# A change to a kernel

A Trainium2 kernel in raw Bass. Each change is traced through the code before it is run; then its result is given, and at the end why.

## The inputs

The reference program's inputs, by name, type and shape:

~~~text
x: float32 [1, 128, 256]
ctx_1024: float32 [1, 12544, 256]
mask_BxSxS2_bf0: bool [1, 128, 12544]
L0_xattn_Wq: float32 [256, 256]
L0_xattn_bq: float32 [256]
L0_xattn_Wk: float32 [256, 256]
L0_xattn_bk: float32 [256]
L0_xattn_Wv: float32 [256, 256]
L0_xattn_bv: float32 [256]
L0_attn_Wqvk: float32 [256, 768]
L0_attn_Wo: float32 [256, 256]
L0_ffn_w_gate: float32 [768, 256]
L0_ffn_w_up: float32 [768, 256]
L0_ffn_w_down: float32 [256, 768]
~~~

## The kernel

This version passes the check below. Parts that the changes do not touch are left out, as marked.

~~~python
import concourse.bass as bass
from concourse import mybir
from contextlib import ExitStack
H = 16
HD = 16
D = H * HD
Q = 128
SK = 12544
F = 768
P = 128
DC = D // P
KT = SK // P
T = 7
NB = KT // T
BK = T * P
HK = BK // 2
HT = H // DC
PR = H // 2
SLOTS = 3
STRIDE = SLOTS + 1
SR = 96
VW = HD + 1
TILE_ROWS = P // 4
PAIR_ROWS = P // 2
MAX_ROWS = (32, 96)
NG = H // 2
PIECES = 4
UP = (6, 8)
GROUPS = [range(g + w * UP[0], g + UP[0] + w * UP[1]) for g in range(0, T * PR, sum(UP)) for w in range(2)]
UNITS = len(GROUPS)
SLOTS_P = 4
V_TILES = [range(t, min(t + 2, T)) for t in range(0, T, 2)]
NV = len(V_TILES)
PROJECTIONS = (("k", 0, 0), None, ("v", 0), None, ("k", 0, 1), None, ("v", 1), None,
               ("k", 1, 0), None, ("v", 2), None, ("k", 1, 1), None, ("v", 3), None)
ROOT_GUESS = 1597463007.0
LEAST = -3.0e38
MAGIC = 12582912.0
TILE_PARTS = (slice(0, 1), slice(1, 3), slice(3, 6))
EPS = 1e-5
BIG = -float(2 ** 60)
BLOCK = 32
FT = F // P
FH = F // 2
LAG = NG // 2
PREPARE_SLOT = 5
WARM_FIRST = 12
WARM_OPEN = 6
WARM_FOLD = 23
WARM_PASS = 5
WARM_SELF = (0, 0, 0, 1)
WARM = (14, 10, 7, 8, 9, 17, 6, 2)
def perceiver_layer(nc: bass.Bass, x_d, ctx_d, maskn_d, maskt_d, wqn_d, wqr_d, bqn_d, bqr_d, wk_d, bk_d, wv_d, bv_d,
                    wqvk_d, wo_d, wgate_d, wup_d, wdown_d, eye_d, headmask_d, pairmask_d, causal_d, out_d):
    f32, f32r, bf16 = mybir.dt.float32, mybir.dt.float32r, mybir.dt.bfloat16
    i32, u8 = mybir.dt.int32, mybir.dt.uint8
    ALU, ACT, AX = mybir.AluOpType, mybir.ActivationFunctionType, mybir.AxisListType
    k_hi_d = nc.dram_tensor("k_hi_scratch", [NB, DC, P, BK], f32, kind="Internal").ap()
    k_lo_d = nc.dram_tensor("k_lo_scratch", [NB, DC, P, BK], f32, kind="Internal").ap()
    v_d = nc.dram_tensor("v_scratch", [NB, P, T * H * VW], f32, kind="Internal").ap()
    with ExitStack() as stack_of_contexts:
        enter = stack_of_contexts.enter_context
        def sb(name, shape, dt=f32):
            return enter(nc.sbuf_tensor(name, shape, dt))
        def sem(name):
            return enter(nc.semaphore(name))
        early = sb("early", [P, 2 * DC * BK + 3 * BK + 2 * T * H * VW])
        ctx_t = early[:, 0:DC * BK]
        staged = early[:, DC * BK:DC * BK + BK].bitcast(bf16).rearrange("p (b h k) -> p b h k", b=2, h=2)
        running_at, o2 = DC * BK + BK, DC * BK + BK + H * HK // 2
        running = early[:, running_at:o2].bitcast(bf16).rearrange("p (h k) -> p h k", h=H)
        v_new = early[:, o2:o2 + 2 * T * H * VW].rearrange("p (b t h w) -> p b t h w", b=2, t=T, h=H)
        WN = 3 * DC * F
        w_raw = early[:, 0:WN]
        late = early[:, WN:WN + 4096]
        ctx_bufs = (ctx_t, sb("ctx_b", [P, DC * BK])[:, :])
        k_hi = sb("k_hi", [P, 2, DC, BK], f32r)
        k_lo = sb("k_lo", [P, DC, BK], f32r)
        k_stack = sb("k_stack", [P, 2, PR, BK], f32r)
        ctx_parts = k_stack[:, 1, :, :].rearrange("p (b c l) k -> p b c l k", b=2, c=2)
        ctx_hi, ctx_lo = ctx_parts[:, :, 0], ctx_parts[:, :, 1]
        middle = sb("middle", [P, 4 * 8 * Q])
        mask_all = middle[:, 0:SK // 4].bitcast(i32)
        wq_rest = middle[:, SK // 4:SK // 4 + DC * PR * P - FT * D]
        probs = [area[:, n * UP[0] * 2 * Q:(UP[0] + n * UP[1]) * 2 * Q] for area in (middle, late) for n in range(2)]
        v_in = sb("v_in", [P, 2 * T * H * VW])
        v_ring = v_in[:, :].rearrange("p (b t h w) -> p b t h w", b=2, t=T, h=H)
# ... lines 88 to 118 left out
        row_max, run_max = block_max[:, :, 2], block_max[:, :, 3]
        peak = sb("peak", [P, 2])
        stats = sb("stats", [P, 24])
        small = sb("small", [P, 16])
        parity_mask = sb("parity_mask", [P, 2])
        magic = sb("magic", [P, 3])
# ... lines 125 to 129 left out
        ps_a = enter(nc.psum_tensor("ps_a", [P, 7, 512], f32))
        ps_k = enter(nc.psum_tensor("ps_k", [P, 512], f32))
        ps_v = ps_a[:, 6, :]
        UNIT_BANK = (0, UP[0] // 2)
# ... lines 134 to 145 left out
        lo_stored = [sem(f"lo_stored{m}") for m in range(DC)]
        v_stored = [sem(f"v_stored{i}") for i in range(2)]
        stack_in = [sem(f"stack_in{i}") for i in range(2)]
        v_back = [sem(f"v_back{i}") for i in range(2)]
        out_stored = sem("out_stored")
        consts_set, row_mask_clear, wq_spread = (sem(n) for n in ("consts_set", "row_mask_clear", "wq_spread"))
        ctx_hi_ready, ctx_split, w_split = sem("ctx_hi_ready"), sem("ctx_split"), sem("w_split")
        high_chunk, low_context = sem("high_chunk"), sem("low_context")
        shared_scored = sem("shared_scored")
        max_copied, run_taken = sem("max_copied"), sem("run_taken")
        k_projected, v_projected, v_evacuated = (sem(n) for n in ("k_projected", "v_projected", "v_evacuated"))
        hi_ready, lo_ready = sem("hi_ready"), sem("lo_ready")
        max_scored, max_taken = sem("max_scored"), sem("max_taken")
        row_max_ready, max_rows_ready = sem("row_max_ready"), sem("max_rows_ready")
        first_rows_set, second_rows_set = sem("first_rows_set"), sem("second_rows_set")
        scored, exp_done, prob_slots_free = (sem(n) for n in ("scored", "exp_done", "prob_slots_free"))
        q_ready, q_projected, q_copied, q_spread = sem("q_ready"), sem("q_projected"), sem("q_copied"), sem("q_spread")
        normed, transposed, transposed_copied = sem("normed"), sem("transposed"), sem("transposed_copied")
        flag_asked, flag_summed, flag_ready = sem("flag_asked"), sem("flag_summed"), sem("flag_ready")
        sums_copied, sums_turned = sem("sums_copied"), sem("sums_turned")
        weights_ready = sem("weights_ready")
        q2_projected, k2_projected, v2_projected, q2_copied, k2_copied, v2_copied = (
            sem(n) for n in ("q2_projected", "k2_projected", "v2_projected", "q2_copied", "k2_copied", "v2_copied"))
        self_scored, self_max_ready, self_lowered, self_exp, self_attended, self_copied, self_turned = (
            sem(n) for n in ("self_scored", "self_max_ready", "self_lowered", "self_exp", "self_attended",
                              "self_copied", "self_turned"))
        variance_ready, root_ready = sem("variance_ready"), sem("root_ready")
        wv_ready, wv_turned, wv_copied, wo_done = sem("wv_ready"), sem("wv_turned"), sem("wv_copied"), sem("wo_done")
        peak_ready, peak_spread = sem("peak_ready"), sem("peak_spread")
        ffn_projected, gate_ready, sig_ready = sem("ffn_projected"), sem("gate_ready"), sem("sig_ready")
        up_scale_ready, up_shifted, up_clipped, up_unshifted, both_scales_ready, up_scaled = (
            sem(n) for n in ("up_scale_ready", "up_shifted", "up_clipped", "up_unshifted", "both_scales_ready", "up_scaled"))
        rows_rounded, gate_scale_ready, gate_shifted = sem("rows_rounded"), sem("gate_scale_ready"), sem("gate_shifted")
        last_scale_ready, part_shifted, part_ready, down_done, result_ready = (
            sem(n) for n in ("last_scale_ready", "part_shifted", "part_ready", "down_done", "result_ready"))
        dve_steps = sem("dve_steps")
        s_probs_t = middle[:, H * Q:2 * H * Q].rearrange("p (j n q) -> p j n q", j=4, n=4)
        w_blocks = w_raw.rearrange("p (n b) -> p n b", b=BLOCK)
        ffn_wt = w_raw[:, DC * F:].rearrange("p (w c o) -> p w c o", w=2, c=DC)
        down_wt = down_w[:, :].rearrange("p (t o) -> p t o", t=FT)
        q2_split = late[:, 0:2 * D].rearrange("p (e m q) -> p e m q", e=2, m=DC)
        k2_t = late[:, H * Q:H * Q + DC * Q].rearrange("p (m k) -> p m k", m=DC)
        v2_sb = late[:, 2304:2304 + H * VW].rearrange("p (h w) -> p h w", h=H)
        sums_sb = late[:, 2688:3200]
        up_q, gate_q = late[:, 0:F], late[:, F:2 * F]
        sig = late[:, 2 * F:3 * F]
        qr = v_in[:, 0:PR * Q].rearrange("p (a q) -> p a q", a=PR)
        qh = v_in[:, PR * Q:2 * PR * Q].rearrange("p (a q) -> p a q", a=PR)
        hidden = late[:, 3 * F:4 * F]
        def wq_rows(c, first, end):
            at, end = (c * PR + first) * P, (c * PR + end) * P
            return down_w[:, at:end] if at < FT * D else wq_rest[:, at - FT * D:end - FT * D]
        def group_heads(u):
            m, e, n = u // 4, u // 2 % 2, u % 2
            rows = ((2, 3), (0, 1)) if n == 0 else ((0, 1), (2, 3))
            return [[(j, m * HT + 2 * j + e) for j in part] for part in rows]
        def copied_rows(u):
            return running[:, 2 * (u ^ 1):2 * (u ^ 1) + 2, :]
        def pair_scores(u, w):
            bank = w * (2 + 2 * (u % 2))
            return ps_a[:, bank:bank + 2, 0:HK]
        def cell(u, k, ab):
            if UP[u % 2] == 8:
                return 2 * ab + k // 4, k % 4
            if ab == 0:
                return (1, k) if k < 2 else (0, k - 2)
            return (2, k) if k < 4 else (1, k - 2)
        def max_rows(ab, part):
            row, a = MAX_ROWS[ab], part * PR // 2
            return (q_stack[row:row + 1, a:a + PR // 2, ab, :],
                    ps_a[row:row + 1, 3 + 2 * part:5 + 2 * part, :].rearrange("p n (a b q) -> p (n a) b q", a=2, b=2)[:, :, ab, :])
        def scored_in(slot):
            u = slot // 2
            return (1, u + LAG) if u < LAG else (0, u - LAG)
        block = enter(nc.Block())
        @block.sync
        def _(sp):
            sp.dma_start(x0[:], x_d).then_inc(x_in, 16)
            sp.dma_start(eye[:], eye_d).then_inc(eye_in, 16)
            sp.dma_start(ctx_t, ctx_d[0]).then_inc(ctx_in[0], 16)
            sp.dma_start(w_kv[:, 0:DC * D], wk_d.rearrange("p c n -> p (c n)")).then_inc(wk_in, 16)
            sp.dma_start(w_kv[:, DC * D:], wv_d.rearrange("p c n -> p (c n)")).then_inc(wv_in, 16)
            sp.dma_start(wqn[:], wqn_d).then_inc(wqn_in, 16)
            sp.dma_start(bqn[:], bqn_d).then_inc(bq_in, 16)
            sp.dma_start(head_mask[:], headmask_d).then_inc(masks_in, 16)
# ... lines 231 to 245 left out
            def load(s, par):
                sp.wait_ge(ctx_split, (s - 1) * PIECES)
                sp.dma_start(ctx_bufs[par], ctx_d[s]).then_inc(ctx_in[par], 16)
            def store_keys(s, par, m):
                sp.wait_ge(hi_ready, (s * DC + m + 1) * 2)
                sp.dma_start(k_hi_d[s, m], k_hi[:, par, m, :].bitcast(f32)).then_inc(hi_stored[par][m], 16)
                sp.wait_ge(lo_ready, (s * DC + m + 1) * 2)
                sp.dma_start(k_lo_d[s, m], k_lo[:, m, :].bitcast(f32)).then_inc(lo_stored[m], 16)
            def store_values(s, par):
                sp.wait_ge(v_evacuated, s * NV + NV)
                sp.dma_start(v_d[s], v_new[:, par].rearrange("p t h w -> p (t h w)")).then_inc(v_stored[par], 16)
# ... lines 257 to 263 left out
            def load_keys(b, par):
                for m in range(DC):
                    for slot in range(1, STRIDE):
                        src = (k_lo_d if slot == 2 else k_hi_d)[b, m]
                        sp.dma_start(k_stack[slot::STRIDE, par, m * PR // 2:(m + 1) * PR // 2, :].bitcast(f32),
                                     src.rearrange("(p r) k -> r p k", r=2 * HD)).then_inc(stack_in[par], 16)
            def load_values(b, par):
                sp.dma_start(v_in[:, par * T * H * VW:(par + 1) * T * H * VW], v_d[b]).then_inc(v_back[par], 16)
            def wait_keys_stored(b):
                for m in range(DC):
                    sp.wait_ge(hi_stored[b][m], 16)
                    sp.wait_ge(lo_stored[m], 16 * (b + 1))
# ... lines 276 to 310 left out
        def _(pool):
            fills = ((zeros_b[:], 0.0),
                     (v_new.rearrange("p b t h w -> p (b t h) w")[:, :, HD:VW], 1.0),
                     (ones_c[:], 1.0), (magic[:, 0:1], MAGIC), (magic[:, 1:2], -MAGIC), (magic[:, 2:3], EPS),
                     (k_stack[:, 0, 0:PR // 2, :].bitcast(f32), 1.0),
                     (k_stack[:, 0, PR // 2:, :].bitcast(f32), 1.0))
# ... lines 317 to 319 left out
            def split_context(s, par, first):
                for n in range(PIECES):
                    pool.wait_ge(ctx_hi_ready, s * PIECES + n + 1)
                    if not first:
                        pool.wait_ge(run_taken, (s - 2) * NG + LAG + 2 * n)
                    c, half = n // 2, slice(n % 2 * HK, (n % 2 + 1) * HK)
                    nc.gpsimd.tensor_tensor(ctx_lo[:, par, c, half], ctx_bufs[par][:, c * BK:(c + 1) * BK][:, half],
                                            ctx_hi[:, par, c, half].bitcast(f32), ALU.subtract).then_inc(ctx_split, 1)
            def load_rows(s, par, first):
                if not first:
                    pool.wait_ge(mask_in[par], (s - par) * 8)
                    pool.wait_ge(max_scored, (s - 1) * NG)
                pool.dma_start(mask_b[:, par, :], maskn_d[s].bitcast(u8)).then_inc(mask_in[par], 16)
            pool.wait_ge(high_chunk, 1)
            nc.gpsimd.tensor_tensor(ctx_lo[:, 0, 0, :], ctx_t[:, 0:BK], ctx_hi[:, 0, 0, :].bitcast(f32),
                                    ALU.subtract).then_inc(ctx_split, PIECES)
            pool.wait_ge(ctx_split, PIECES)
            for n, (fill, value) in enumerate(fills[-2:]):
# ... lines 338 to 373 left out
        def _(act):
            def high_context(s, par):
                act.wait_ge(ctx_in[par], (s - par) * 8 + 16)
                nc.scalar.copy(ctx_hi[:, par].rearrange("p c k -> p (c k)"), ctx_bufs[par]).then_inc(ctx_hi_ready, PIECES)
            def high_piece(s, par, n):
                c, half = n // 2, slice(n % 2 * HK, (n % 2 + 1) * HK)
                act.wait_ge(ctx_in[par], (s - par) * 8 + 16)
                nc.scalar.copy(ctx_hi[:, par, c, half], ctx_bufs[par][:, c * BK:(c + 1) * BK][:, half]).then_inc(ctx_hi_ready, 1)
# ... lines 382 to 395 left out
            def evacuate_keys(s, par, m, n, first):
                act.wait_ge(k_projected, (s * DC + m) * 2 + n + 1)
                if not first and n == 0:
                    act.wait_ge(hi_stored[par][m], (s - par) * 8)
                nc.scalar.activation(k_hi[:, par, m, n * HK:(n + 1) * HK], ps_k[:, 0:HK], ACT.Identity,
                                     bias=bk[:, m:m + 1]).then_inc(hi_ready, 1)
            def evacuate_values(s, par, k):
                act.wait_ge(v_projected, s * NV + k + 1)
                tiles = V_TILES[k]
                nc.scalar.copy(v_new[:, par, tiles[0]:tiles[-1] + 1, :, 0:HD],
                               ps_v[:, 0:len(tiles) * D].rearrange("p (t h d) -> p t h d", t=len(tiles), h=H)
                               ).then_inc(v_evacuated, 1)
            def copy_scores(s, u):
                act.wait_ge(max_scored, s * NG + u + 1)
                if isinstance(s, int) and s == 0:
                    nc.scalar.copy(copied_rows(u), pair_scores(u, 0)).then_inc(run_taken, 1)
                else:
                    act.wait_ge(run_taken, s * NG + u - 1)
                    nc.scalar.copy(staged[:, u % 2], pair_scores(u, 0)).then_inc(max_copied, 1)
# ... lines 415 to 454 left out
                act.wait_ge(max_rows_ready, 2 * part + 2)
                nc.scalar.mul(*max_rows(0, part), 1.0).then_inc(first_rows_set, 1)
            for par in range(2):
                act.wait_ge(v_stored[par], 16 * NB // 2)
            with act.Fori(0, NB // 2) as i:
                for u in range(2 * UNITS):
                    n = i * 2 * UNITS + u
                    act.wait_ge(scored, n + 1)
                    act.wait_ge(prob_slots_free, n + 1)
                    width = len(GROUPS[u % UNITS]) * 2 * Q
                    nc.scalar.activation(probs[u % SLOTS_P][:, 0:width],
                                         ps_a[:, UNIT_BANK[u % 2]:UNIT_BANK[u % 2] + UP[u % 2] // 2, :].rearrange("p a n -> p (a n)"),
                                         ACT.Exp).then_inc(exp_done, 1)
            def root(nth):
                act.wait_ge(variance_ready, nth)
                nc.scalar.activation(small[:, 2:3], stats[:, 9:10], ACT.Sqrt, bias=magic[:, 2:3]).then_inc(root_ready, 1)
            nc.scalar.activation(stats[:, 20:21], magic[:, 0:1], ACT.Sqrt)
            root(1)
            nc.scalar.activation(stats[:, 21:22], magic[:, 1:2], ACT.Exp)
            act.wait_ge(k2_projected, 1)
            nc.scalar.copy(k2_t.rearrange("p m k -> p (m k)"), ps_v[:, 0:D]).then_inc(k2_copied, 1)
            act.wait_ge(v2_projected, 1)
            nc.scalar.copy(v2_sb[:, :, 0:HD], ps_a[:, 5, 0:D].rearrange("p (h d) -> p h d", h=H)).then_inc(v2_copied, 1)
            for j in range(4):
                act.wait_ge(self_lowered, j + 1)
                nc.scalar.activation(s_probs_t[:, j].rearrange("p n q -> p (n q)"), flipped_banks[j], ACT.Exp,
                                     scale=1.0 / D ** 0.5).then_inc(self_exp, 1)
            nc.scalar.activation(stats[:, 22:23], magic[:, 0:1], ACT.Sqrt)
            root(2)
            nc.scalar.activation(stats[:, 23:24], magic[:, 0:1], ACT.Sigmoid)
            act.wait_ge(transposed, 3)
            nc.scalar.copy(xt[:, :, :].rearrange("p c q -> p (c q)"), ps_k[:, 0:D]).then_inc(transposed_copied, 1)
            act.wait_ge(gate_scale_ready, 1)
            nc.scalar.activation(gate_q[:, FH:F], ps_a[:, 3, 0:FH], ACT.Identity, bias=magic[:, 0:1],
                                 scale=small[:, 9:10]).then_inc(gate_shifted, 1)
            act.wait_ge(gate_ready, 1)
            nc.scalar.activation(sig, gate_q, ACT.Sigmoid).then_inc(sig_ready, 1)
            act.wait_ge(up_scale_ready, 1)
            nc.scalar.activation(up_q.rearrange("p (n f) -> p n f", n=2), ps_a[:, 0:2, 0:FH], ACT.Identity,
                                 bias=magic[:, 0:1], scale=small[:, 13:14]).then_inc(up_shifted, 1)
            act.wait_ge(up_clipped, 1)
            nc.scalar.activation(up_q, up_q, ACT.Identity, bias=magic[:, 1:2]).then_inc(up_unshifted, 1)
            act.wait_ge(up_unshifted, 1)
            act.wait_ge(both_scales_ready, 1)
            nc.scalar.activation(up_q, up_q, ACT.Copy, scale=small[:, 14:15]).then_inc(up_scaled, 1)
            act.wait_ge(last_scale_ready, 1)
            for part in TILE_PARTS[1:]:
                columns = hidden[:, part.start * Q:part.stop * Q]
                nc.scalar.activation(columns, columns, ACT.Identity, bias=magic[:, 0:1],
                                     scale=small[:, 9:10]).then_inc(part_shifted, 1)
            act.wait_ge(result_ready, 1)
            act.dma_start(out_d, x3[:]).then_inc(out_stored, 16)
        @block.vector
        def _(dve):
            steps = [0]
            def link(instruction):
                steps[0] += 1
                instruction.then_inc(dve_steps, 1)
                dve.wait_ge(dve_steps, steps[0])
            def layernorm(src):
                link(nc.vector.bn_stats(stats[:, 0:6], src))
                link(nc.vector.bn_aggr(stats[:, 8:10], stats[:, 0:6]))
                link(nc.vector.tensor_scalar(small[:, 0:1], stats[:, 9:10], 1e-5, None, ALU.add))
                nc.vector.tensor_scalar(small[:, 1:2], small[:, 0:1], -0.5, None, ALU.mult)
                link(nc.vector.tensor_scalar(small[:, 2:3].bitcast(i32), small[:, 0:1].bitcast(i32), -0.5, ROOT_GUESS,
                                             ALU.mult, ALU.add))
                for n in range(3):
                    y, better = small[:, 2 + n:3 + n], small[:, 3 + n:4 + n]
                    link(nc.vector.tensor_scalar(small[:, 6:7], y, y, small[:, 1:2], ALU.mult, ALU.mult))
                    link(nc.vector.tensor_scalar(better, small[:, 6:7], 1.5, y, ALU.add, ALU.mult))
                return nc.vector.tensor_scalar(xn[:], src, stats[:, 8:9], small[:, 5:6], ALU.subtract, ALU.mult)
            def layernorm_by_root(nth, src):
                link(nc.vector.bn_stats(stats[:, 0:6], src))
                nc.vector.bn_aggr(stats[:, 8:10], stats[:, 0:6]).then_inc(variance_ready, 1)
                dve.wait_ge(variance_ready, nth)
                nc.vector.tensor_scalar(small[:, 1:2], stats[:, 9:10], EPS, -0.5, ALU.add, ALU.mult)
                dve.wait_ge(root_ready, nth)
                link(nc.vector.reciprocal(small[:, 3:4], small[:, 2:3]))
                link(nc.vector.tensor_scalar(small[:, 6:7], small[:, 3:4], small[:, 3:4], small[:, 1:2], ALU.mult, ALU.mult))
                link(nc.vector.tensor_scalar(small[:, 5:6], small[:, 6:7], 1.5, small[:, 3:4], ALU.add, ALU.mult))
                return nc.vector.tensor_scalar(xn[:], src, stats[:, 8:9], small[:, 5:6], ALU.subtract, ALU.mult)
            def copy_turned(nth, psum):
                dve.wait_ge(transposed, nth)
                nc.vector.tensor_copy(xt[:, :, :].rearrange("p c q -> p (c q)"), psum).then_inc(transposed_copied, 1)
# ... lines 539 to 543 left out
            nc.vector.tensor_tensor(ctx_lo[:, 0, 1, :], ctx_t[:, BK:2 * BK], ctx_hi[:, 0, 1, :].bitcast(f32),
                                    ALU.subtract).then_inc(low_context, 1)
            for part in range(2):
                dve.wait_ge(w_high, part + 1)
                nc.vector.tensor_tensor(w_lo[:, part].rearrange("p c n -> p (c n)"), w_kv[:, part * DC * D:(part + 1) * DC * D],
                                        w_hi[:, part].rearrange("p c n -> p (c n)").bitcast(f32),
                                        ALU.subtract).then_inc(w_split, 1)
            dve.wait_ge(bq_in, 16)
            dve.wait_ge(masks_in, 32)
            def low_keys(s, par, m, n):
                half = slice(n * HK, (n + 1) * HK)
                dve.wait_ge(hi_ready, (s * DC + m) * 2 + n + 1)
                if n == 0 and not (isinstance(s, int) and s == 0):
                    dve.wait_ge(lo_stored[m], s * 16)
                nc.vector.scalar_tensor_tensor(k_lo[:, m, half], ps_k[:, 0:HK], bk[:, m:m + 1],
                                               k_hi[:, par, m, half].bitcast(f32), ALU.add,
                                               ALU.subtract).then_inc(lo_ready, 1)
            link(nc.vector.tensor_reduce(parity_mask[:], head_mask[:, :].rearrange("p (j e) -> p e j", e=2), AX.X, ALU.max))
            dve.wait_ge(q_projected, 1)
            for m in range(DC):
# ... lines 564 to 570 left out
            dve.wait_ge(mask_all_in, 16)
            nc.vector.tensor_reduce(flag_f[:], mask_all, AX.X, ALU.max).then_inc(flag_asked, 1)
            dve.wait_ge(rows_in, 16 * 2 * STRIDE)
            link(nc.vector.tensor_scalar(bqr[:], bqr[:], HD ** -0.5, None, ALU.mult))
            dve.wait_ge(flag_summed, 1)
            nc.vector.tensor_scalar(flag_i[0:1, 0:1], ps_a[0:1, 3, 0:1], 0.0, None, ALU.is_gt).then_inc(flag_ready, 1)
            low_keys(0, 0, 0, 1)
            dve.wait_ge(q_projected, 2)
            link(nc.vector.tensor_tensor(row_mask[:, 4:6], row_mask[:, 0:4:2], row_mask[:, 1:4:2], ALU.add))
            link(nc.vector.tensor_scalar(row_mask[:, 5:6], row_mask[:, 5:6], -2.0, None, ALU.mult))
            link(nc.vector.tensor_tensor(row_mask[:, 4:5], row_mask[:, 4:5], row_mask[:, 5:6], ALU.add))
            nc.vector.scalar_tensor_tensor(qr, ps_a[:, 4:6, :].rearrange("p a (b q) -> p (a b) q", q=Q), HD ** -0.5,
                                           bqr[:].unsqueeze(2).to_broadcast([P, PR, Q]), ALU.mult,
                                           ALU.add).then_inc(q_copied, 1)
            def maximum(s, par, u):
                known = isinstance(s, int)
                dve.wait_ge(max_scored, s * NG + u + 1)
                nc.vector.tensor_reduce(block_max[:, 2 * u:2 * u + 2, par], pair_scores(u, 1), AX.X, ALU.max).then_inc(max_taken, 1)
                if not (known and s == 0):
                    if u % LAG == 0:
                        dve.wait_ge(run_taken, (s - 1) * NG + LAG + u)
                    dve.wait_ge(max_copied, (s - 1) * NG + u + 1)
                    nc.vector.tensor_tensor(copied_rows(u), copied_rows(u), staged[:, u % 2], ALU.max).then_inc(run_taken, 1)
            def fold_block_maxima(s, par):
                dve.wait_ge(max_taken, s * NG + NG)
                dve.wait_ge(row_max_ready, s + 1)
                nc.vector.tensor_tensor(row_max, row_max, block_max[:, :, par], ALU.max).then_inc(row_max_ready, 1)
            def step(s, par, slots=range(0, H, 2)):
                for slot in slots:
                    work = PROJECTIONS[slot]
                    if work[0] == "k":
                        low_keys(s, par, work[1], work[2])
                    of_last, u = scored_in(slot)
                    maximum(s - of_last, (1 - par) if of_last else par, u)
                    if u == NG - 1:
                        fold_block_maxima(s - 1, 1 - par)
# ... lines 607 to 617 left out
            while width >= HK // 16:
                link(nc.vector.tensor_tensor(running[:, :, 0:width], running[:, :, 0:width], running[:, :, width:2 * width],
                                             ALU.max))
                width //= 2
            link(nc.vector.tensor_reduce(run_max, running[:, :, 0:2 * width], AX.X, ALU.max))
            nc.vector.tensor_reduce(neg_max[:], block_max[:, :, :], AX.X, ALU.max,
                                    negate=True).then_inc(row_max_ready, 1)
            dve.wait_ge(q_spread, 8)
            for part in range(2):
                dve.wait_ge(max_rows_ready, 2 * part + 2)
                nc.vector.tensor_scalar(*max_rows(1, part), 1.0, None, ALU.mult).then_inc(second_rows_set, 1)
            dve.wait_ge(ffn_w_in, 48)
            scale_b = w_scale[:, :].unsqueeze(2).to_broadcast([P, WN // BLOCK, BLOCK])
            rec_b = w_rec[:, :].unsqueeze(2).to_broadcast([P, WN // BLOCK, BLOCK])
            link(nc.vector.tensor_reduce(w_scale[:], w_blocks, AX.X, ALU.max, apply_absolute_value=True))
            link(nc.vector.tensor_scalar(w_scale[:], w_scale[:], 1.0 / 7.0, 1e-12, ALU.mult, ALU.max))
            link(nc.vector.reciprocal(w_rec[:], w_scale[:]))
            link(nc.vector.tensor_tensor(w_blocks, w_blocks, rec_b, ALU.mult))
            link(nc.vector.tensor_scalar(w_raw, w_raw, MAGIC, MAGIC, ALU.add, ALU.subtract))
            link(nc.vector.tensor_scalar(w_raw, w_raw, 7.0, -8.0, ALU.min, ALU.max))
            link(nc.vector.tensor_tensor(w_blocks, w_blocks, scale_b, ALU.mult))
            link(nc.vector.transpose(down_w[:], w_raw[:, 2 * DC * F:]))
# ... lines 640 to 660 left out
            for j in range(4):
                dve.wait_ge(self_scored, 1)
                nc.vector.tensor_reduce(self_max[:, 4 * j:4 * j + 4], ps_a[:, j, :].rearrange("p (n k) -> p n k", n=4),
                                        AX.X, ALU.max, negate=True).then_inc(self_max_ready, 1)
            for half in range(2):
                dve.wait_ge(self_attended, half + 1)
# ... lines 667 to 680 left out
            link(nc.vector.tensor_tensor(x2[:], ps_x[:, 0:D], x1[:], ALU.add))
            def ask_peak(views):
                for n, view in enumerate(views):
                    last = nc.vector.tensor_reduce(peak[:, n:n + 1], view, AX.X, ALU.max, apply_absolute_value=True)
                last.then_inc(peak_ready, 1)
            def scales(nth, count, at):
                dve.wait_ge(peak_spread, nth)
                link(nc.vector.tensor_reduce(small[:, at:at + 1], ps_x[:, 0:count * P], AX.X, ALU.max))
                link(nc.vector.tensor_scalar(small[:, at:at + 1], small[:, at:at + 1], 1.0 / 32767.0, 1e-12,
                                             ALU.mult, ALU.max))
                return nc.vector.reciprocal(small[:, at + 1:at + 2], small[:, at:at + 1])
            def shift_up(dst, src, at):
                return nc.vector.tensor_scalar(dst, src, small[:, at + 1:at + 2], MAGIC, ALU.mult, ALU.add)
            def limit(dst):
                return nc.vector.tensor_scalar(dst, dst, MAGIC + 32767.0, MAGIC - 32768.0, ALU.min, ALU.max)
            layernorm_by_root(2, x2[:]).then_inc(normed, 1)
            dve.wait_ge(normed, 3)
            ask_peak([xn[:]])
            link(scales(1, 1, 8))
            dve.wait_ge(transposed_copied, 3)
            turned_rows = xt[:, :, :].rearrange("p c q -> p (c q)")
            link(shift_up(turned_rows, turned_rows, 8))
            link(limit(turned_rows))
            nc.vector.tensor_scalar(turned_rows, turned_rows, MAGIC, small[:, 8:9], ALU.subtract, ALU.mult).then_inc(rows_rounded, 1)
            up_ps, gate_ps = ps_a[:, 0:2, 0:FH], ps_a[:, 2:4, 0:FH]
            for n in range(2):
                dve.wait_ge(ffn_projected, n + 1)
                last = nc.vector.tensor_reduce(peak[:, n:n + 1], gate_ps[:, n, :], AX.X, ALU.max, apply_absolute_value=True)
            last.then_inc(peak_ready, 1)
            scales(2, 2, 8).then_inc(gate_scale_ready, 1)
            dve.wait_ge(gate_scale_ready, 1)
            link(shift_up(gate_q[:, 0:FH], gate_ps[:, 0, :], 8))
            dve.wait_ge(gate_shifted, 1)
            link(limit(gate_q))
            nc.vector.tensor_scalar(gate_q, gate_q, MAGIC, small[:, 8:9], ALU.subtract, ALU.mult).then_inc(gate_ready, 1)
            dve.wait_ge(ffn_projected, 4)
            ask_peak([up_ps[:, n, :] for n in range(2)])
            dve.wait_ge(sig_ready, 1)
            link(nc.vector.tensor_scalar(sig, sig, 65535.0 / 65536.0, MAGIC / 65536.0, ALU.min, ALU.add))
            scales(3, 2, 12).then_inc(up_scale_ready, 1)
            link(nc.vector.scalar_tensor_tensor(hidden, sig, MAGIC / 65536.0, gate_q, ALU.subtract, ALU.mult))
            ask_peak([hidden])
            dve.wait_ge(up_shifted, 1)
            limit(up_q).then_inc(up_clipped, 1)
            link(scales(4, 1, 8))
            nc.vector.tensor_scalar(small[:, 14:15], small[:, 8:9], small[:, 12:13], None, ALU.mult).then_inc(both_scales_ready, 1)
            link(shift_up(hidden, hidden, 8))
            link(limit(hidden))
            dve.wait_ge(up_scaled, 1)
            link(nc.vector.scalar_tensor_tensor(hidden, hidden, MAGIC, up_q, ALU.subtract, ALU.mult))
            ask_peak([hidden])
            scales(5, 1, 8).then_inc(last_scale_ready, 1)
            dve.wait_ge(last_scale_ready, 1)
            for n, part in enumerate(TILE_PARTS):
                at = slice(part.start * Q, part.stop * Q)
                columns = hidden[:, at]
                if n == 0:
                    link(shift_up(columns, columns, 8))
                else:
                    dve.wait_ge(part_shifted, n)
                link(limit(columns))
                nc.vector.tensor_scalar(columns, columns, MAGIC, None, ALU.subtract).then_inc(part_ready, 1)
            dve.wait_ge(down_done, 1)
            nc.vector.scalar_tensor_tensor(x3[:], ps_k[:, 0:D], small[:, 8:9], x2[:], ALU.mult, ALU.add).then_inc(result_ready, 1)
        @block.tensor
        def _(pe):
            part_pairs = ((w_hi, ctx_hi), (w_hi, ctx_lo), (w_lo, ctx_hi))
            terms = [(w, part, c) for w, part in part_pairs for c in range(DC)]
            def project_keys(s, par, m, n):
                if not (isinstance(s, int) and s == 0 and m == 0 and n == 0):
                    pe.wait_ge(lo_ready, (s * DC + m) * 2 + n)
                for k, (w, part, c) in enumerate(terms):
                    last = nc.tensor.matmul(ps_k[:, 0:HK], w[:, 0, c, m * P:(m + 1) * P],
                                            part[:, par, c, n * HK:(n + 1) * HK], start=(k == 0), stop=(k == len(terms) - 1))
                last.then_inc(k_projected, 1)
            def project_values(s, par, k):
                if not (isinstance(s, int) and s == 0 and k == 0):
                    pe.wait_ge(v_evacuated, s * NV + k)
                for n, t in enumerate(V_TILES[k]):
                    for j, (w, part, c) in enumerate(terms):
                        last = nc.tensor.matmul(ps_v[:, n * D:(n + 1) * D], part[:, par, c, t * P:(t + 1) * P],
                                                w[:, 1, c, :], start=(j == 0), stop=(j == len(terms) - 1))
                last.then_inc(v_projected, 1)
            def project(s, par, slot):
                work = PROJECTIONS[slot]
                if work is None:
                    return
                if work[0] == "k":
                    project_keys(s, par, *work[1:])
                else:
                    project_values(s, par, work[1])
            def score_for_max(s, par, u, masked):
                m, n = u // 4, u % 2
                if u % LAG == 0:
                    pe.wait_ge(hi_ready, (s * DC + m + 1) * 2)
                if isinstance(s, int) and s * NG + u == 1:
                    pe.wait_ge(q_copied, 1)
# ... lines 778 to 788 left out
                for w, part in enumerate(group_heads(u)):
                    for at, (j, head) in enumerate(part):
                        rows = slice(j * TILE_ROWS, (j + 1) * TILE_ROWS)
                        outs.append(pair_scores(u, w)[:, at, :])
                        last = nc.tensor.matmul(outs[-1], q_pair[rows, head % 2, m, :], k_hi[rows, par, m, keys],
                                                start=True, stop=not masked, skip_group_check=True)
# ... lines 795 to 799 left out
            def keep_clock(bank, count):
                for _ in range(count):
                    nc.tensor.matmul(bank, zeros_b[:, 0:P], zeros_b[:], start=True, stop=True)
# ... lines 803 to 835 left out
            def attend(masked):
                pe.wait_ge(q_ready, 1)
                pe.wait_ge(eyes_set, 3)
                def slots(s, par, which):
                    for slot in which:
                        project(s, par, slot)
                        of_last, u = scored_in(slot)
                        score_for_max(s - of_last, (1 - par) if of_last else par, u, masked)
                def step(s, par):
                    pe.wait_ge(ctx_split, (s + 1) * PIECES)
                    slots(s, par, range(0, H, 2))
# ... lines 847 to 856 left out
                pe.wait_ge(v_evacuated, NB * NV)
                columns = [head for u in range(NG) for _, head in group_heads(u)[1]]
                for h in range(H):
                    last = nc.tensor.matmul(ps_a[MAX_ROWS[h % 2]:MAX_ROWS[h % 2] + 1, 3 + h // 4, (h % 4) * Q:(h % 4 + 1) * Q], neg_max[:, columns.index(h):columns.index(h) + 1], eye_b[:],
                                            start=True, stop=True)
                    if h % 4 == 3:
# ... lines 863 to 867 left out
                def score(b_par, u, shared, opening=False):
                    base = UNIT_BANK[u % 2]
                    if masked:
                        places = [(cell(u, k, ab), g // PR) for k, g in enumerate(GROUPS[u]) for ab in range(2)]
                        for (bank, at), t in places:
                            nc.tensor.matmul(ps_a[:, base + bank, at * Q:(at + 1) * Q], big_eye[:],
                                             mask_b[:, b_par, t * P:(t + 1) * P], start=(at == 0), stop=False,
                                             skip_group_check=True)
                    for k, g in enumerate(GROUPS[u]):
# ... lines 877 to 880 left out
                        for ab in range(2):
                            bank, at = cell(u, k, ab)
                            if UP[u % 2] == 6 and (k, ab) == (4, 1):
                                pe.wait_ge(shared_scored, shared)
                            half = slice(ab * PAIR_ROWS, (ab + 1) * PAIR_ROWS)
                            last = nc.tensor.matmul(ps_a[:, base + bank, at * Q:(at + 1) * Q],
                                                    k_stack[half, b_par, a, t * P:(t + 1) * P], q_stack[half, a, ab, :],
                                                    start=not masked, stop=True, skip_group_check=True)
# ... lines 889 to 891 left out
                def add_up(b_par, u, slot):
                    for k in range(2 * len(GROUPS[u])):
                        t, h = divmod(2 * GROUPS[u][0] + k, H)
                        j, c = h % 4, h // 4
                        bank, at = cell(u, k // 2, k % 2)
                        col = bank * 4 + at
                        last = nc.tensor.matmul(attended[32 * j:32 * j + VW, c * Q:(c + 1) * Q], v_ring[:, b_par, t, h, :],
                                                probs[slot][:, col * Q:(col + 1) * Q], start=False, stop=False,
                                                skip_group_check=True)
                    last.then_inc(prob_slots_free, 1)
                def arrive(b, par):
                    pe.wait_ge(stack_in[par], (b - par) * 48 + 96)
                    if masked:
                        pe.wait_ge(mask_t_in[par], (b - par) * 8 + 16)
# ... lines 906 to 932 left out
            def finish():
# ... lines 934 to 937 left out
                def turn_rows(nth):
                    pe.wait_ge(normed, nth)
                    for c in range(DC):
                        last = nc.tensor.transpose(ps_k[:, c * Q:(c + 1) * Q], xn[:, c * P:(c + 1) * P], eye[:])
                    last.then_inc(transposed, 1)
                for j in range(4):
                    nc.tensor.matmul(ps_a[:, j, :], big_eye[:], causal_b[:, :].unsqueeze(1).to_broadcast([P, 4, Q]),
                                     start=True, stop=False, skip_group_check=True)
                keep_clock(ps_v, WARM[0])
                turn_rows(2)
                pe.wait_ge(transposed_copied, 2)
                pe.wait_ge(attn_w_in, 32)
                def project_rows(out, at):
                    for c in range(DC):
                        last = nc.tensor.matmul(out, wqvk[:, c, at:at + P], xt[:, c, :], start=(c == 0), stop=(c == DC - 1))
                    return last
                for m in range(DC):
# ... lines 955 to 962 left out
                def self_scores(banks, flipped):
                    for m in range(DC):
                        for e in range(2):
                            for j in range(4):
                                rows = slice(j * TILE_ROWS, (j + 1) * TILE_ROWS)
                                q, keys = q2_split[rows, e, m, :], k2_t[rows, m, :]
                                n = 2 * m + e
                                last = nc.tensor.matmul(banks[j][:, n * Q:(n + 1) * Q], keys if flipped else q, q if flipped else keys,
                                                        start=False, stop=not flipped, skip_group_check=True)
                    return last
                def causal_terms(js):
                    for j in js:
                        nc.tensor.matmul(flipped_banks[j], causal_b[:], big_eye[:].unsqueeze(1).to_broadcast([P, 4, Q]),
                                         start=True, stop=False, skip_group_check=True)
# ... lines 977 to 983 left out
                def lower(j):
                    pe.wait_ge(self_max_ready, j + 1)
                    for n in range(4):
                        at = 4 * j + n
                        last = nc.tensor.matmul(flipped_banks[j][:, n * Q:(n + 1) * Q], self_max[:, at:at + 1].to_broadcast([P, P]),
                                                eye_b[:], start=False, stop=True, skip_group_check=True)
                    last.then_inc(self_lowered, 1)
                def attend_self(j):
                    pe.wait_ge(self_exp, j + 1)
                    for n in range(4):
                        h = n // 2 * HT + 2 * j + n % 2
                        last = nc.tensor.matmul(ps_a[32 * n:32 * n + VW, j // 2, j * Q:(j + 1) * Q], v2_sb[:, h, :], s_probs_t[:, j, n, :],
                                                start=True, stop=True, skip_group_check=True)
                    return last
# ... lines 998 to 1004 left out
                for j in range(4):
                    pe.wait_ge(self_copied, j // 2 + 1)
                    last = nc.tensor.transpose(ps_x[:, j * P:(j + 1) * P], sums_sb[:, j * P:(j + 1) * P], eye[:])
                    if j % 2:
                        last.then_inc(self_turned, 1)
                keep_clock(ps_v, WARM[7])
                pe.wait_ge(wv_ready, 1)
                for c in range(DC):
# ... lines 1013 to 1018 left out
                def spread_peaks(nth, count):
                    pe.wait_ge(peak_ready, nth)
                    for n in range(count):
                        last = nc.tensor.matmul(ps_x[:, n * P:(n + 1) * P], peak[:, n:n + 1].to_broadcast([P, P]), eye[:],
                                                start=True, stop=True)
                    last.then_inc(peak_spread, 1)
                keep_clock(ps_v, WARM[1])
                turn_rows(3)
                spread_peaks(1, 1)
                keep_clock(ps_v, WARM[2])
                pe.wait_ge(weights_ready, 1)
                pe.wait_ge(rows_rounded, 1)
                for w in (1, 0):
                    for t in range(FT):
# ... lines 1033 to 1038 left out
                        if t % 3 == 2:
                            last.then_inc(ffn_projected, 1)
                keep_clock(ps_v, WARM[3])
                spread_peaks(3, 2)
                keep_clock(ps_v, WARM[4])
                spread_peaks(4, 1)
                keep_clock(ps_v, WARM[5])
                spread_peaks(5, 1)
                keep_clock(ps_v, WARM[6])
                for n, part in enumerate(TILE_PARTS):
                    pe.wait_ge(part_ready, n + 1)
                    for t in range(part.start, part.stop):
                        last = nc.tensor.matmul(ps_k[:, 0:D], hidden[:, t * Q:(t + 1) * Q], down_wt[:, t, :], start=(t == 0), stop=(t == FT - 1))
                last.then_inc(down_done, 1)
            for masked in (False, True):
# ... lines 1054 to 1056 left out
def kernel(x, ctx_1024, mask_BxSxS2_bf0, L0_xattn_Wq, L0_xattn_bq, L0_xattn_Wk, L0_xattn_bk, L0_xattn_Wv, L0_xattn_bv,
# ... lines 1058 to 1061 left out
    def chunks(w):
        return np.ascontiguousarray(np.asarray(w).reshape(-1, P, np.asarray(w).shape[1]).transpose(1, 0, 2))
    def squares(w):
        n_out, n_in = np.asarray(w).shape
        w = np.asarray(w).reshape(n_out // 32, 32, n_in // P, P // 32, 32)
        return w.transpose(3, 1, 2, 0, 4).reshape(P, n_in // P * n_out)
    def words(a):
        return np.ascontiguousarray(a).view(np.int32)
# ... lines 1070 to 1072 left out
    arrays = {
# ... lines 1074 to 1083 left out
        "wv": chunks(np.asarray(L0_xattn_Wv).T),
        "bv": np.broadcast_to(np.asarray(L0_xattn_bv)[None, :], (P, D)),
        "wqvk": chunks(L0_attn_Wqvk),
        "wo": chunks(L0_attn_Wo),
# ... lines 1088 to 1090 left out
        "eye": np.eye(P, dtype=np.float32),
        "headmask": (rows[:, None] // HD == np.arange(HT)[None, :]).astype(np.float32),
        "pairmask": (rows[:SR, None] % 32 // HD == np.arange(2)[None, :]).astype(np.float32),
        "causal": (rows[None, :] > rows[:, None]).astype(np.float32),
    }
    nc = bacc.Bacc("TRN2", target_bir_lowering=False, num_devices=1)
    inputs, args = {}, []
    for name, a in arrays.items():
        a = np.ascontiguousarray(a)
        inputs[f"in_{name}"] = a
        args.append(nc.dram_tensor(f"in_{name}", a.shape, mybir.dt.from_np(a.dtype), kind="ExternalInput").ap())
    out = nc.dram_tensor("out", (Q, D), mybir.dt.float32, kind="ExternalOutput").ap()
# ... lines 1103 to 1106 left out
~~~

## The check

Each version is built for the chip and then run in the instruction-level simulator with its race detector on. The run must end, and the outputs must be finite and agree with the reference within bounds. A version can fail by a data race, a semaphore race, a deadlock, NaN or inf, wrong values, a read of memory that it has not written, or a refusal by the build. The simulator fills memory that was never written with NaN and refuses most reads of bytes that still belong to an earlier tile.

## Change 1, to the kernel above

~~~diff
--- before.py
+++ after.py
@@ -49,7 +49,7 @@
 WARM_FOLD = 23
 WARM_PASS = 5
 WARM_SELF = (0, 0, 0, 1)
-WARM = (14, 10, 7, 8, 9, 17, 6, 2)
+WARM = (14, 10, 7, 8, 9, 13, 6, 2)
 def perceiver_layer(nc: bass.Bass, x_d, ctx_d, maskn_d, maskt_d, wqn_d, wqr_d, bqn_d, bqr_d, wk_d, bk_d, wv_d, bv_d,
                     wqvk_d, wo_d, wgate_d, wup_d, wdown_d, eye_d, headmask_d, pairmask_d, causal_d, out_d):
     f32, f32r, bf16 = mybir.dt.float32, mybir.dt.float32r, mybir.dt.bfloat16
@@ -178,6 +178,7 @@
         rows_rounded, gate_scale_ready, gate_shifted = sem("rows_rounded"), sem("gate_scale_ready"), sem("gate_shifted")
         last_scale_ready, part_shifted, part_ready, down_done, result_ready = (
             sem(n) for n in ("last_scale_ready", "part_shifted", "part_ready", "down_done", "result_ready"))
+        gate_size_ready, signs_taken, signs_ready = sem("gate_size_ready"), sem("signs_taken"), sem("signs_ready")
         dve_steps = sem("dve_steps")
         s_probs_t = middle[:, H * Q:2 * H * Q].rearrange("p (j n q) -> p j n q", j=4, n=4)
         w_blocks = w_raw.rearrange("p (n b) -> p n b", b=BLOCK)
@@ -192,6 +193,8 @@
         qr = v_in[:, 0:PR * Q].rearrange("p (a q) -> p a q", a=PR)
         qh = v_in[:, PR * Q:2 * PR * Q].rearrange("p (a q) -> p a q", a=PR)
         hidden = late[:, 3 * F:4 * F]
+        gate_size = middle[:, 0:F]
+        gate_sign, up_sign = (middle[:, F + n * FH:F + (n + 1) * FH].bitcast(bf16) for n in range(2))
         def wq_rows(c, first, end):
             at, end = (c * PR + first) * P, (c * PR + end) * P
             return down_w[:, at:end] if at < FT * D else wq_rest[:, at - FT * D:end - FT * D]
@@ -487,8 +490,12 @@
             act.wait_ge(gate_scale_ready, 1)
             nc.scalar.activation(gate_q[:, FH:F], ps_a[:, 3, 0:FH], ACT.Identity, bias=magic[:, 0:1],
                                  scale=small[:, 9:10]).then_inc(gate_shifted, 1)
+            nc.scalar.activation(gate_sign.rearrange("p (n f) -> p n f", n=2), ps_a[:, 2:4, 0:FH], ACT.Sign).then_inc(signs_taken, 1)
             act.wait_ge(gate_ready, 1)
             nc.scalar.activation(sig, gate_q, ACT.Sigmoid).then_inc(sig_ready, 1)
+            nc.scalar.activation(gate_size, gate_q, ACT.Abs).then_inc(gate_size_ready, 1)
+            act.wait_ge(ffn_projected, 4)
+            nc.scalar.activation(up_sign.rearrange("p (n f) -> p n f", n=2), ps_a[:, 0:2, 0:FH], ACT.Sign).then_inc(signs_taken, 1)
             act.wait_ge(up_scale_ready, 1)
             nc.scalar.activation(up_q.rearrange("p (n f) -> p n f", n=2), ps_a[:, 0:2, 0:FH], ACT.Identity,
                                  bias=magic[:, 0:1], scale=small[:, 13:14]).then_inc(up_shifted, 1)
@@ -496,7 +503,7 @@
             nc.scalar.activation(up_q, up_q, ACT.Identity, bias=magic[:, 1:2]).then_inc(up_unshifted, 1)
             act.wait_ge(up_unshifted, 1)
             act.wait_ge(both_scales_ready, 1)
-            nc.scalar.activation(up_q, up_q, ACT.Copy, scale=small[:, 14:15]).then_inc(up_scaled, 1)
+            nc.scalar.activation(up_q, up_q, ACT.Abs, scale=small[:, 14:15]).then_inc(up_scaled, 1)
             act.wait_ge(last_scale_ready, 1)
             for part in TILE_PARTS[1:]:
                 columns = hidden[:, part.start * Q:part.stop * Q]
@@ -717,18 +724,20 @@
             ask_peak([up_ps[:, n, :] for n in range(2)])
             dve.wait_ge(sig_ready, 1)
             link(nc.vector.tensor_scalar(sig, sig, 65535.0 / 65536.0, MAGIC / 65536.0, ALU.min, ALU.add))
+            link(nc.vector.tensor_scalar(sig, sig, MAGIC / 65536.0, None, ALU.subtract))
             scales(3, 2, 12).then_inc(up_scale_ready, 1)
-            link(nc.vector.scalar_tensor_tensor(hidden, sig, MAGIC / 65536.0, gate_q, ALU.subtract, ALU.mult))
-            ask_peak([hidden])
+            dve.wait_ge(gate_size_ready, 1)
+            nc.vector.tensor_tensor_reduce(hidden, sig, gate_size, 1.0, 0.0, ALU.mult, ALU.max, peak[:, 0:1]).then_inc(peak_ready, 1)
             dve.wait_ge(up_shifted, 1)
             limit(up_q).then_inc(up_clipped, 1)
             link(scales(4, 1, 8))
             nc.vector.tensor_scalar(small[:, 14:15], small[:, 8:9], small[:, 12:13], None, ALU.mult).then_inc(both_scales_ready, 1)
             link(shift_up(hidden, hidden, 8))
-            link(limit(hidden))
+            link(nc.vector.tensor_scalar(hidden, hidden, MAGIC + 32767.0, MAGIC, ALU.min, ALU.subtract))
             dve.wait_ge(up_scaled, 1)
-            link(nc.vector.scalar_tensor_tensor(hidden, hidden, MAGIC, up_q, ALU.subtract, ALU.mult))
-            ask_peak([hidden])
+            nc.vector.tensor_tensor_reduce(hidden, hidden, up_q, 1.0, 0.0, ALU.mult, ALU.max, peak[:, 0:1]).then_inc(peak_ready, 1)
+            dve.wait_ge(signs_taken, 2)
+            nc.vector.tensor_tensor(gate_sign, gate_sign, up_sign, ALU.mult).then_inc(signs_ready, 1)
             scales(5, 1, 8).then_inc(last_scale_ready, 1)
             dve.wait_ge(last_scale_ready, 1)
             for n, part in enumerate(TILE_PARTS):
@@ -738,8 +747,10 @@
                     link(shift_up(columns, columns, 8))
                 else:
                     dve.wait_ge(part_shifted, n)
-                link(limit(columns))
-                nc.vector.tensor_scalar(columns, columns, MAGIC, None, ALU.subtract).then_inc(part_ready, 1)
+                if n == 0:
+                    dve.wait_ge(signs_ready, 1)
+                link(nc.vector.tensor_scalar(columns, columns, MAGIC + 32767.0, MAGIC, ALU.min, ALU.subtract))
+                nc.vector.tensor_tensor(columns, columns, gate_sign[:, at], ALU.mult).then_inc(part_ready, 1)
             dve.wait_ge(down_done, 1)
             nc.vector.scalar_tensor_tensor(x3[:], ps_k[:, 0:D], small[:, 8:9], x2[:], ALU.mult, ALU.add).then_inc(result_ready, 1)
         @block.tensor
~~~

### Trace

1. The hunks in order.
   - `WARM[5]` goes from 17 to 13. It feeds `keep_clock(ps_v, WARM[5])`, which writes bank 6.
   - New semaphores are `gate_size_ready`, `signs_taken` and `signs_ready`.
   - New views are `gate_size = middle[:, 0:768]`, and `gate_sign` and `up_sign` at `middle[:, 768:1152]` and `middle[:, 1152:1536]`, each read as 768 bf16.
   - ScalarE gains Sign of `ps_a[:, 2:4]`, Abs of `gate_q`, a wait `ffn_projected >= 4`, and Sign of `ps_a[:, 0:2]`.
   - ScalarE's scaling of `up_q` becomes Abs with scale.
   - VectorE splits off the subtract on `sig`. Two `tensor_tensor_reduce` replace multiply plus `ask_peak`. A product of the signs is added.
   - The final loop clips, subtracts MAGIC and multiplies by `gate_sign[:, at]`.

2. Warm matmuls. `for _ in range(count)` issues fewer zero matmuls, with no semaphore attached. They write `ps_v`, which is `ps_a[:, 6, :]`. No wait count depends on them, so this closes.

3. Does the new memory hold live data? `probs[0]` is `middle[:, 0:1536]`, since 6 * 2 * 128 = 1536. The new views end exactly at 1536. `s_probs_t` starts at 16 * 128 = 2048, and `wq_rest` starts at 3136. `mask_all` covers 0:3136 but is overwritten by the exponentials. The last PE readers of `probs[0]` are in `add_up`. PE later produces `ffn_projected`, which VectorE waits on before `gate_scale_ready`, and ScalarE waits on that before the first Sign. PE matmuls complete in program order, as the Trainium skill's TensorE page states, so the old reads are over. Lines 88 to 118 are left out and might name another view of `middle`; nothing printed does.

4. Shapes. `gate_sign.rearrange("p (n f) -> p n f", n=2)` is [128, 2, 384], and so is `ps_a[:, 2:4, 0:FH]`. The output is bf16 in SBUF, so the 4-byte write rule of PSUM does not apply. The final slices are 0:128, 128:384 and 384:768 of 768 elements, all inside. `hidden` is fp32 and the sign is bf16; VectorE converts stream elements. All operands start at partition 0, so no quadrant mismatch arises.

5. ScalarE waits. The first Sign follows `gate_scale_ready >= 1`. VectorE raises it after `ffn_projected >= 2` and the second peak exchange, so banks 2 and 3 are written. The order of the gate and up groups follows `for w in (1, 0)`: gate gives 1 and 2, up gives 3 and 4. The second Sign waits `ffn_projected >= 4` itself. PE needs nothing from ScalarE in the printed lines of that loop after `rows_rounded`. Lines 1033 to 1038 are left out; they hold its matmuls and presumably the second spread. VectorE waits for 4 at the same stage already, so no cycle appears.

6. Abs of the gate. `act.wait_ge(gate_ready, 1)` precedes both Sigmoid and Abs, and both only read `gate_q`. `gate_size_ready` reaches 1, and VectorE waits for it before reading `gate_size`. ScalarE raises it before its wait for `up_scale_ready`, so neither side blocks the other.

7. The peak chain. `peak_ready` is 1 after `xn`, 2 after gate and 3 after up. The first fused reduction gives 4 and the second 5. PE consumes `spread_peaks(3, 2)`, then `(4, 1)`, then `(5, 1)`. `peak[:, 0:1]` is rewritten for 4 only after `scales(3, ...)` saw `peak_spread >= 3`, and for 5 only after `scales(4, ...)`. The PE reads are therefore over. The removed `link` on `hidden` is replaced: the fused instruction raises `peak_ready` itself, PE answers with `peak_spread`, and `scales(4, 1, 8)` waits before `shift_up(hidden, ...)`. The same holds for the second before `scales(5, ...)`.

8. Other VectorE neighbours. The new subtract on `sig` is linked before the fused reduction reads it. The second fused reduction follows a link on `hidden` and `up_scaled >= 1`. The sign product waits `signs_taken >= 2`; both increments come from ScalarE in order, so 2 means both Signs completed. It raises `signs_ready`, waited on at n = 0 before the first read of the product. In the loop, clip-subtract is linked, and the multiply raises `part_ready` three times, as PE expects.

9. Values. Sigmoid is non-negative, and so is |gate|, so `hidden` >= 0 and a max starting from 0.0 equals the former absolute maximum. Adding MAGIC rounds symmetrically, so magnitude and sign may be separated. The upper clip 32767 stays; the lower clip cannot bind for non-negative values. `up_q` before Abs is unshifted by -MAGIC, and its scale is positive, so Abs yields its size. Where a quantised size is 0 the sign does not matter. The product of -1, 0 or 1 is exact in bf16. The fused call reads as out, two inputs, scale 1.0, start 0.0, mult, max, accumulator. The Trainium skill does not give this call's argument order; the code suits that meaning.

10. Do two engines touch one PSUM bank? After `gate_scale_ready`, VectorE reads bank 2 in `shift_up(gate_q[:, 0:FH], gate_ps[:, 0, :], 8)`. ScalarE reads bank 3, then its Sign reads banks 2 and 3, and nothing orders this Sign against the VectorE read. Likewise `ask_peak([up_ps[:, n, :] ...])` and the up Sign both start from `ffn_projected >= 4` on banks 0 and 1. Every one of these accesses is a read, so no byte changes under another access. The Trainium skill's PSUM page says that even two reads on one bank and quadrant collide on silicon, which makes this a real hazard there. Whether the simulator's detector counts two reads as a conflict cannot be read from the code. The older printed code, such as `pair_scores(u, 0)` against `pair_scores(u, 1)`, keeps such concurrent reads in separate banks or quadrants, so it does not settle the point.

11. PSUM writes near the new reads. After the up group, PE writes `ps_x`, `ps_v` and `ps_k`. The definition of `ps_x` is left out, yet it must lie outside banks 0 to 3: peaks are spread into it while the gate and up results still await their shifted reads. The new reads come no later than `up_shifted`, which already reads banks 0 and 1; the gate Sign ends before the Sigmoid on the in-order ScalarE queue. No write meets them.

12. Weighing. Values, counts and waits all close. The riskiest access is the pair of unordered same-bank reads in step 10; it fails only if read against read is treated as a bank conflict. Next are the unseen builder rules for the fused reduction. With no write involved and every data dependence covered by waits such as those on `signs_taken`, `gate_size_ready` and `peak_ready`, the forecast leans to a pass, with a bank conflict as the main alternative.

Verdict before the run: it passes the check (chance of passing: 64 in 100).

### Result

The version failed with a data race.

~~~text
PsumBankConflict: PSUM bank conflict (core 0): Activation READ(ps_a) and the earlier DVE READ(ps_a) both use PSUM bank 2, partitions 0-31, and nothing orders them: the earlier instruction is DVE instruction #379 and engine Activation is only synchronized with DVE instructions through #378.
Prior Instruction I-1517 : DVE TensorScalarPtr wait:S[gate_scale_ready]>=1 out=[dt.float32@early_set+5376:[[10080, 128], [1, 384]]] in=[dt.float32@ps_a_set+1024:[[3584, 128], [1, 384]], dt.float32@small_set+9:[[16, 128], [1, 1]], 12582912] op0=AluOpType.mult reverse0=False op1=AluOpType.add reverse1=False apply_transpose=False is_tensor_scalar_addr=False is_scalar_tensor_tensor=False is_tensor_tensor_scan=False negate_second_output=False  update:S[dve_steps]++1
Current Instruction I-1036 : ACT Activation out=[dt.bfloat16@middle_set+1536:[[8192, 128], [1, 768]]] in=[dt.float32@ps_a_set+1024:[[3584, 128], [512, 2], [1, 384]], 0, 1, 0] func=ActivationFunctionType.Sign  update:S[signs_taken]++1
~~~

## Trying a fix

Step 10 found it: ScalarE's gate Sign (I-1036) meets VectorE #379, the bank 2 `shift_up`, while ScalarE is synchronized only through #378. The up Sign races `ask_peak` likewise. `gate_ready` and `up_scale_ready` already follow those reads, so each Sign belongs behind its wait.

~~~diff
--- before.py
+++ after.py
@@ -491,13 +491,12 @@
             nc.scalar.activation(gate_q[:, FH:F], ps_a[:, 3, 0:FH], ACT.Identity, bias=magic[:, 0:1],
                                  scale=small[:, 9:10]).then_inc(gate_shifted, 1)
-            nc.scalar.activation(gate_sign.rearrange("p (n f) -> p n f", n=2), ps_a[:, 2:4, 0:FH], ACT.Sign).then_inc(signs_taken, 1)
             act.wait_ge(gate_ready, 1)
             nc.scalar.activation(sig, gate_q, ACT.Sigmoid).then_inc(sig_ready, 1)
             nc.scalar.activation(gate_size, gate_q, ACT.Abs).then_inc(gate_size_ready, 1)
-            act.wait_ge(ffn_projected, 4)
-            nc.scalar.activation(up_sign.rearrange("p (n f) -> p n f", n=2), ps_a[:, 0:2, 0:FH], ACT.Sign).then_inc(signs_taken, 1)
+            nc.scalar.activation(gate_sign.rearrange("p (n f) -> p n f", n=2), ps_a[:, 2:4, 0:FH], ACT.Sign).then_inc(signs_taken, 1)
             act.wait_ge(up_scale_ready, 1)
             nc.scalar.activation(up_q.rearrange("p (n f) -> p n f", n=2), ps_a[:, 0:2, 0:FH], ACT.Identity,
                                  bias=magic[:, 0:1], scale=small[:, 13:14]).then_inc(up_shifted, 1)
+            nc.scalar.activation(up_sign.rearrange("p (n f) -> p n f", n=2), ps_a[:, 0:2, 0:FH], ACT.Sign).then_inc(signs_taken, 1)
             act.wait_ge(up_clipped, 1)
             nc.scalar.activation(up_q, up_q, ACT.Identity, bias=magic[:, 1:2]).then_inc(up_unshifted, 1)
~~~

The gate Sign now follows `gate_ready`, and the up Sign follows `up_scale_ready`, so VectorE's reads of the same banks are over. `signs_taken` still reaches 2, and neither Sign waits on anything behind `signs_ready`, so no cycle forms. The remaining risks are a left-out use of banks 0 to 3 or of `middle`, and a fault in the fused reductions that the first stop hid. These weigh less than the closed orderings. Chance of passing: 84 in 100.

The patched version passed the check.

The pass confirms that the moved Signs meet no conflict that the check reports; the up Sign's move was not tested alone, and the patched version was not run on a chip. The patch cures the fault with waits that ScalarE already had, and it keeps both Signs. It gives up the overlap of the gate Sign with VectorE's bank 2 `shift_up`, and that of the up Sign with `ask_peak`.

## Why change 1 failed

The deciding rule, on the PSUM page that step 10 cites, is that two engines must not use one bank and quadrant at once, reads included. Before the change, ScalarE read only bank 3 after `gate_scale_ready` while VectorE read bank 2, and it read banks 0 and 1 only after `up_scale_ready`.

A chip is exposed too: the page reports ScalarE and VectorE reads on one bank and quadrant raising the error and mostly returning wrong data. Whether these two overlap in time was not run.

The trace in hindsight. Step 10 found the pair, the bank and the missing order, then set it aside: "Whether the simulator's detector counts two reads as a conflict cannot be read from the code." Step 12 carried this into a pass. The PSUM page that step 10 cites includes reads against reads, so the chip's rule was at hand, and the result shows that the detector applies it.

The printed code pointed the same way. The unchanged code split the gate's banks between the engines, `ps_a[:, 3, 0:FH]` for ScalarE and `gate_ps[:, 0, :]` for VectorE. `pair_scores(u, 0)` and `pair_scores(u, 1)` also lie in different banks.

Step 12's "Values, counts and waits all close" is false of the waits, since none orders the gate Sign against the bank 2 `shift_up`. Its "With no write involved" applied the rule for ordinary bytes to PSUM. Step 5 called the ScalarE waits sufficient for data and left out bank sharing. The message names only the pair on bank 2; the second pair named in step 10, on banks 0 and 1, is ordered in the patched version by `up_scale_ready`.

To carry over. When a change makes two engines access one PSUM bank in the same 32-partition quadrant, find the waits that order the two accesses, even if both only read. A semaphore raised before one engine's later read of that bank does not cover that read.
